# A change to a kernel

A Trainium2 kernel in Tile for eight cores. Each change is traced through the code before it is run; then its result is given, and at the end why.

## The inputs

From the reference program:

~~~python
kernel_name = 'mk_hybrid_d1_jaxref_r8_4b864a'
~~~

The reference program's inputs, by name, type and shape, before any split over the cores:

~~~text
L0_attn_a_hidden_states: bfloat16 [32, 256, 128]
L0_attn_a_Wq: bfloat16 [128, 128]
L0_attn_a_bq: bfloat16 [128]
L0_attn_a_Wk: bfloat16 [128, 128]
L0_attn_a_bk: bfloat16 [128]
L0_attn_a_Wv: bfloat16 [128, 128]
L0_attn_a_bv: bfloat16 [128]
L0_attn_a_rel_bias: bfloat16 [32, 16]
L0_attn_b_qkv_proj: bfloat16 [384, 128]
L0_attn_b_qkv_bias: bfloat16 [384]
L0_attn_b_out_proj: bfloat16 [128, 128]
L0_attn_b_out_bias: bfloat16 [128]
L0_ffn_sg: bfloat16 [352, 128]
L0_ffn_su: bfloat16 [352, 128]
L0_ffn_sd: bfloat16 [128, 352]
L0_ffn_rg: bfloat16 [7, 352, 128]
L0_ffn_ru: bfloat16 [7, 352, 128]
L0_ffn_rd: bfloat16 [7, 128, 352]
L0_ffn_wr: bfloat16 [7, 128]
L0_ffn_rb: bfloat16 [7]
~~~

## The kernel

This version passes the check below. Parts that the changes do not touch are left out, as marked.

~~~python
import numpy as np
import ml_dtypes
import concourse.bass as bass
import concourse.tile as tile
from concourse import mybir
from contextlib import ExitStack
BF = mybir.dt.bfloat16
F16 = mybir.dt.float16
F32 = mybir.dt.float32
ACT = mybir.ActivationFunctionType
ALU = mybir.AluOpType
AX = mybir.AxisListType
PSUM = bass.MemoryType.PSUM
SCALE = 8.0 ** -0.5
GROUPS = [list(range(8))]
# ... lines 16 to 28 left out
def _const_table():
# ... lines 30 to 33 left out
    def add(name, arr):
        nonlocal pos
        full = np.zeros((128, arr.shape[1]), np.float32)
        full[:arr.shape[0]] = arr
        cols[name] = (pos, pos + arr.shape[1])
        pos += arr.shape[1]
        parts.append(full)
# ... lines 41 to 55 left out
def kernel(tc, ins, outs):
    nc = tc.nc
    out = outs[0]
    I = {k.replace("L0_", ""): v for k, v in ins.items()}
    with ExitStack() as es:
        cp = es.enter_context(tc.tile_pool(name="const", bufs=1))
        wp = es.enter_context(tc.tile_pool(name="work", bufs=2))
        sp = es.enter_context(tc.tile_pool(name="small", bufs=4))
        tiles = {}
        def T(name, shape, dt):
            if name not in tiles:
                tiles[name] = cp.tile(shape, dt, name=name)
            return tiles[name]
        xin = I["attn_a_hidden_states"]
        x_bf = T("x_bf", [128, 2, 2, 2, 128], BF)
        cst, col = _const_table()
        cdram = nc.inline_tensor(cst.astype(np.float16), name="ctab")
        idram = nc.inline_tensor(np.eye(128).astype(ml_dtypes.bfloat16), name="itab")
        ctab = T("ctab_sb", [128, cst.shape[1]], F16)
        identb = T("identb", [128, 128], BF)
        relb = T("relb", [128, 16], BF)
        nc.gpsimd.memset(relb[:], 0.0)
        wqkv = T("wqkv", [128, 3, 128], BF)
        bqk = T("bqk", [128, 2], BF)
        bv_bc = T("bv_bc", [128, 128], BF)
        rb_bc = T("rb_bc", [128, 7], BF)
# ... lines 82 to 98 left out
        nc.gpsimd.dma_start(out=rb_bc[:], in_=I["ffn_rb"].rearrange("(o h) -> o h", o=1).broadcast_to([128, 7]))
        nc.gpsimd.dma_start(out=bo_bc[:], in_=I["attn_b_out_bias"].rearrange("(o h) -> o h", o=1).broadcast_to([128, 128]))
        def C(name, rows=128):
            a, b = col[name]
            return ctab[0:rows, a:b]
        ident, flip, onehot, onesB, hones = C("ident"), C("flip"), C("onehot", 32), C("onesB"), C("hones")
# ... lines 105 to 122 stand in the diff
        uT = T("uT", [128, 8, 352], BF)
        wbT = T("wbT", [128, 384], BF)
        woT = T("woT", [128, 128], BF)
        dnat = T("dnat", [128, 22, 128], BF)
        dT = T("dT", [128, 22, 128], BF)
        def load_weights(after):
            L = []
            tr = lambda o, i: L.append(nc.sync.dma_start_transpose(out=o, in_=i))
            ld = lambda o, i: L.append(nc.sync.dma_start(out=o, in_=i))
            R = I["ffn_rd"]
            S = I["ffn_sd"]
            ld(wr_n[:], I["ffn_wr"][:, :])
            tr(gT[:, 0:1, :], I["ffn_sg"][:, :])
            tr(gT[:, 1:8, :].rearrange("h e i -> h (e i)").unsqueeze(1), I["ffn_rg"].rearrange("e i h -> (e i) h"))
            tr(uT[:, 0:1, :], I["ffn_su"][:, :])
            tr(uT[:, 1:8, :].rearrange("h e i -> h (e i)").unsqueeze(1), I["ffn_ru"].rearrange("e i h -> (e i) h"))
            ld(dnat[:, 0:2, :].rearrange("p a b -> p (a b)"), S[:, 0:256])
            ld(dnat[:, 2:16, :].rearrange("p (e c) i -> p e (c i)", c=2), R[:, :, 0:256].rearrange("e h i -> h e i"))
            ld(dnat[:, 16:20, 64:128], R[0:7:2, :, 256:320].rearrange("e h i -> h e i"))
            ld(dnat[:, 17:20, 0:64], R[1:7:2, :, 256:320].rearrange("e h i -> h e i"))
            ld(dnat[:, 16, 0:64], S[:, 256:320])
            for k in range(1, 4):
                ld(dnat[:, 20:22, 32 * k:32 * k + 32], R[k - 1:7:4, :, 320:352].rearrange("e h i -> h e i"))
            ld(dnat[:, 20, 0:32], S[:, 320:352])
            ld(dnat[:, 21, 0:32], R[3, :, 320:352])
            tr(wbT[:].unsqueeze(1), I["attn_b_qkv_proj"][:, :])
            tr(woT[:].unsqueeze(1), I["attn_b_out_proj"][:, :])
            ld(bbn[:], I["attn_b_qkv_bias"].rearrange("(i c) -> i c", c=3))
            for x in L:
                if after is not None:
                    order(x, after)
        def order(later, earlier):
            tc.add_manual_dep(later.ins, earlier.ins.name, mybir.DependencyInfo(mybir.DependencyClass.NoSync, mybir.DependencyReason.DATA),
                              reason="queue order")
        bbn = T("bbn", [128, 3], BF)
# ... lines 158 to 176 stand in the diff
            st = sp.tile([128, n, 6], F32, name="ln_st", tag=f"ln_st{n}")
            mv = sp.tile([128, n, 2], F32, name="ln_mv", tag=f"ln_mv{n}")
            rs = sp.tile([128, n], F32, name="ln_rs", tag=f"ln_rs{n}")
            ve = sp.tile([128, n], F32, name="ln_ve", tag=f"ln_ve{n}")
            for i in range(n):
                nc.vector.bn_stats(out=st[:, i, :], in_=src(tiles[i]))
            for i in range(n):
                nc.vector.bn_aggr(out=mv[:, i, :], in_=st[:, i, :])
            nc.vector.tensor_scalar_add(out=ve[:], in0=mv[:, :, 1], scalar1=1e-5)
            pw = nc.gpsimd.tensor_tensor(out=rs[:], in0=ve[:], in1=negh[:, 0:n], op=ALU.pow)
            yield pw
            yield None
            for i in range(n):
                (eng or nc.vector).tensor_scalar(out=dst[:, tiles[i], :], in0=src(tiles[i]), scalar1=mv[:, i, 0:1], scalar2=rs[:, i:i + 1],
                                                 op0=ALU.subtract, op1=ALU.mult)
            yield None
        def ffn_prep(which, hf, t0, nt, xsrc, ready, pm, nd, by_dma=False):
            N = nt * 128
            xnt = wp.tile([128, nt, 128], F16, name="xnt", tag=f"xnt{nt}")
            src = lambda i: xsrc[:, hf * 4 + t0 + i, :]
            for pr in range(nt // 2):
                while not ready(t0 // 2 + pr):
# ... lines 199 to 204 stand in the diff
            yield
            xT = wp.tile([128, N], F16, name="xT", tag=f"xT{nt}")
            nc.vector.tensor_copy(out=xT[:], in_=pt[:].rearrange("p a b -> p (a b)"))
# ... lines 208 to 216 stand in the diff
            nc.vector.tensor_tensor(out=lg[:, :, 0:7], in0=pl[:], in1=rb_f[:].unsqueeze(1).broadcast_to([128, nt, 7]), op=ALU.add)
            mx = sp.tile([128, nt, 8], F32, name="mx", tag=f"mx{nt}")
            for t in range(nt):
                nc.vector.max(out=mx[:, t, :], in_=lg[:, t, :])
            df = sp.tile([128, nt], F32, name="df", tag=f"df{nt}")
            nc.vector.tensor_tensor(out=df[:], in0=mx[:, :, 0], in1=mx[:, :, 1], op=ALU.subtract)
            th = sp.tile([128, nt], F32, name="th", tag=f"th{nt}")
            nc.scalar.activation(out=th[:], in_=df[:], func=ACT.Tanh, scale=0.5)
            k1 = sp.tile([128, nt, 8], F32, name="k1", tag=f"k1{nt}")
            nc.vector.tensor_tensor(out=k1[:], in0=lg[:], in1=mx[:, :, 0:1].broadcast_to([128, nt, 8]), op=ALU.is_ge)
# ... lines 227 to 232 stand in the diff
            nc.vector.tensor_tensor(out=k2[:], in0=k2[:], in1=w2[:].unsqueeze(2).broadcast_to([128, nt, 8]), op=ALU.mult)
# ... lines 234 to 239 stand in the diff
                    nc.tensor.transpose(pw[:, t, :], wc[:, t, :], ident)
                yield
                wT = wp.tile([8, N], F16, name="wT8", tag="wT8")
                nc.vector.tensor_copy(out=wT[:], in_=pw[:].rearrange("p a b -> p (a b)"))
                wd = nc.dram_tensor(f"wd{which}{hf}{int(len(drams))}", [8, N], F16)
                drams.append(wd)
# ... lines 246 to 250 left out
                for i in range(7):
                    nc.gpsimd.tensor_tensor(out=xw[:, i + 1, :], in0=xT[:], in1=wb[:, i, :], op=ALU.mult)
                st[which, hf, t0][2][0] = 7
                return
            wt = wtp[which][hf][:, t0:t0 + nt]
            nc.vector.tensor_tensor(out=wt.rearrange("p t (r k) -> p t k r", r=4)[:, :, 0:2, :],
# ... lines 257 to 262 stand in the diff
            yield
            wT = wp.tile([128, N], F16, name="wT", tag=f"wT{nt}")
            nc.vector.tensor_copy(out=wT[:], in_=pw[:].rearrange("p a b -> p (a b)"))
            pbs = {}
            def bcast(i):
                r, k = i % 4, i // 4
# ... lines 269 to 275 stand in the diff
                    bcast(i + 1)
                if i < nd:
                    nc.vector.tensor_tensor(out=xw[:, i + 1, :], in0=xT[:], in1=pbs[i][:], op=ALU.mult)
                else:
                    wb = wp.tile([128, N], F16, name="wb", tag=f"wb{nt}")
                    nc.scalar.copy(out=wb[:], in_=pbs[i][:])
                    nc.gpsimd.tensor_tensor(out=xw[:, i + 1, :], in0=xT[:], in1=wb[:], op=ALU.mult)
                st[which, hf, t0][2][0] = i + 1
                yield
        CHUNKS = [0, 1, 2, 3, 4, 5, 16, 6, 7, 17, 8, 9, 20, 10, 11, 18, 12, 13, 14, 15, 19, 21]
        def up(dst, w, ci, xs):
            if ci < 16:
                nc.tensor.matmul(dst, lhsT=w[:, ci // 2, ci % 2 * 128:ci % 2 * 128 + 128], rhs=xs(ci // 2))
                return
            n, e0, i0 = (2, 2 * (ci - 16), 256) if ci < 20 else (4, 4 * (ci - 20), 320)
# ... lines 291 to 297 stand in the diff
            acc = ps.tile([128, nt, 128], F32, name="acc", tag="acc")
            pend = []
            top = lambda ci: ci // 2 if ci < 16 else 2 * (ci - 16) + 1 if ci < 20 else 4 * (ci - 20) + 3
            def down(ci, hh):
                for t in range(nt):
                    nc.tensor.matmul(acc[:, t, :], lhsT=hh[:, t * 128:(t + 1) * 128], rhs=dT[:, ci, :],
                                     start=(ci == CHUNKS[0] and t == 0), stop=True, skip_group_check=True)
            for ci in CHUNKS:
                bg(0)
                while have[0] < top(ci):
                    bg(2)
                x = ps.tile([128, 2, 512], F32, name="gu", tag="x")
# ... lines 310 to 320 stand in the diff
                else:
                    nc.vector.tensor_tensor(out=hh[:], in0=sg[:], in1=u, op=ALU.mult)
# ... lines 323 to 328 stand in the diff
            nc.vector.tensor_tensor(out=dst, in0=acc[:], in1=xsrc[:, hf * 4 + t0:hf * 4 + t0 + nt, :], op=ALU.add)
        xn = T("xn", [128, 2, 2, 2, 128], F16)
        xres = T("xres", [128, 2, 4, 128], F32)
# ... lines 332 to 401 stand in the diff
                o = 0
                for s in srcs:
                    n = s.shape[0]
                    nc.tensor.transpose(pw[:, o:o + n], s, identb[0:n, 0:n])
                    o += n
# ... lines 407 to 414 stand in the diff
                for i, (bp, r, j) in enumerate(grp):
                    h = 4 * r + j
                    if bp not in pvt:
                        pvt[bp] = [psM.tile([128, 2, 16, 9], F32, name="pvo", tag="acc"), 0]
                    o, cnt = pvt[bp]
                    for bb in range(2):
                        for kc in range(2):
                            c0 = bb * 256 + (1 - kc) * 128
                            v = Vx[:, bp, bb, h, :] if hf == 1 and kc == 0 and not safe else Vt[:, bp, kc, bb, h, :]
                            nc.tensor.matmul(o[:, bb, h, :], lhsT=pt_[:, i, c0:c0 + 128], rhs=v,
                                             start=(cnt == 0 and bb == 0 and kc == 0), stop=True, skip_group_check=True)
                    pvt[bp][1] += 1
                    if pvt[bp][1] == 16:
                        rc = sp.tile([128, 2, 16], F32, name="rc", tag="rc")
                        nc.vector.reciprocal(out=rc[:], in_=o[:, :, :, 8])
                        at = wp.tile([128, 2, 16, 8], F32, name="at", tag="at")
                        nc.vector.tensor_tensor(out=at[:], in0=o[:, :, :, 0:8],
                                                in1=rc[:].unsqueeze(3).broadcast_to([128, 2, 16, 8]), op=ALU.mult)
                        nc.vector.tensor_tensor(out=x1[:, hf * 4 + 2 * bp:hf * 4 + 2 * bp + 2, :], in0=at[:].rearrange("p a h d -> p a (h d)"),
                                                in1=xres[:, hf, 2 * bp:2 * bp + 2, :], op=ALU.add)
                        x1_ready.add((hf, bp))
            prev = None
            for grp in groups:
                n = len(grp)
                pT = wp.tile([128, 2, 512], BF, name="pT", tag="pT", bufs=3)
                if not safe:
                    sc = psM.tile([128, 2, 512], F32, name="sc", tag="x")
# ... lines 442 to 477 stand in the diff
                            nc.tensor.matmul(sq[:, hf, :], lhsT=toep[:, r, j, :], rhs=flip, start=False, stop=True, skip_group_check=True)
                            nm = sp.tile([128, 1], F32, name="nm", tag="nm")
                            nc.vector.tensor_reduce(out=nm[:], in_=sq[:], axis=AX.XY, op=ALU.max)
                            nc.vector.tensor_scalar_mul(out=nm[:], in0=nm[:], scalar1=-1.0)
                            pq_ = wp.tile([128, 2, 128], BF, name="pq_", tag="pq_")
                            nc.scalar.activation(out=pq_[:], in_=sq[:], func=ACT.Exp, bias=nm[:])
                            pp = psM.tile([128, 2, 128], BF, name="pp", tag="m")
                            for kc in range(2):
# ... lines 486 to 493 stand in the diff
                inc = cc.remote_dma_broadcast_einops(x2r[hf][:], x2s[hf][:], remote_sem=recv, rearrange="R (S p) t f -> S (R p) t f")
                cc.wait_inc(recv, inc, acquire=[x2r[hf][:]])
        def attn_b(hf, safe, psM, extra):
            mt = lambda shape, dt, name: psM.tile(shape, dt, name=name, tag="m")
# ... lines 498 to 503 stand in the diff
            yield
# ... lines 505 to 510 stand in the diff
            Xm = wp.tile([128, 4, 32, 16], F16, name="Xm", tag="Xm")
            pk = mt([128, 512], F32, "pkb")
            nc.tensor.matmul(pk[:], lhsT=wbT[:, 1:384:3], rhs=xbT[:])
            pq = mt([128, 512], F32, "pqb")
            nc.tensor.matmul(pq[:], lhsT=wbT[:, 0:384:3], rhs=xbT[:])
            yield
            nc.scalar.activation(out=f2(Kb[:]), in_=pk[:], func=ACT.Identity, bias=bbf[:, 1:2])
# ... lines 518 to 524 stand in the diff
                                     start=(i == 0), stop=True, skip_group_check=True)
            for j in range(4):
                nc.vector.tensor_scalar_mul(out=Xm[:, j], in0=(QTb if safe else Kb)[:], scalar1=maskJ[:, j:j + 1])
                if j == 1:
# ... lines 529 to 533 left out
            def scores(rr):
# ... lines 535 to 541 left out
                for n in range(16):
                    for r in rr:
                        rs = slice(32 * r, 32 * r + 32)
                        nc.tensor.matmul(sr[r][:, :, n], lhsT=XmV[rs, :, n], rhs=(Kb if safe else QTb)[rs, :, n],
                                         tile_position=(32 * r, 0), start=(n == 0), stop=True, skip_group_check=True)
            def exps(rr):
                for r in rr:
# ... lines 549 to 552 left out
                    sv = sr[r].rearrange("p m n -> p n m")
                    nc.vector.tensor_reduce(out=mx_[:], in_=sv, axis=AX.X, op=ALU.max)
                    e1 = wp.tile([128, 16, 32], F32, name="e1", tag="e1")
                    nc.vector.tensor_tensor(out=e1[:], in0=sv, in1=mx_[:].unsqueeze(2).broadcast_to([128, 16, 32]), op=ALU.subtract)
                    e2 = wp.tile([128, 16, 32], BF, name="e2", tag="e2")
                    nc.scalar.activation(out=e2[:], in_=e1[:], func=ACT.Exp)
                    e3 = wp.tile([128, 16, 32], BF, name="e3", tag="e3")
# ... lines 560 to 566 stand in the diff
                vb(1)
                yield
                exps([0, 1])
                vb(2)
                vb(3)
                yield
                scores([2, 3])
                yield
                exps([2, 3])
            else:
# ... lines 577 to 592 stand in the diff
                for r in range(4):
                    for nn in range(4):
                        nc.tensor.matmul(po_[t // 2][32 * nn:32 * nn + 32, t % 2, r, :], lhsT=PT[:, r, :, 4 * t + nn], rhs=Vbd[hf][:, 4 * t + nn, r, :],
                                         tile_position=(0, 32 * nn), start=(t % 2 == 0 and r == 0), stop=True, skip_group_check=True)
# ... lines 597 to 608 left out
            pt = mt([128, 4, 128], F16, "ptO")
# ... lines 610 to 616 left out
            px = mt([128, 4, 128], F32, "px")
            for i in range(4):
                nc.tensor.matmul(px[:, i, :], lhsT=outT[:, i * 128:(i + 1) * 128], rhs=woT[:])
            yield
# ... lines 621 to 643 stand in the diff
            nc.tensor.matmul(pbo[:], lhsT=bbn[:, 2:3].broadcast_to([128, 128]), rhs=woT[:])
            yield
            nc.vector.tensor_tensor(out=bot[:], in0=pbo[:], in1=bo_bc[:], op=ALU.add)
            yield
        def forward(safe):
            k = int(safe)
# ... lines 650 to 652 left out
            queue = []
            def bg(n=1):
                for _ in range(n):
                    while queue:
                        try:
                            next(queue[0])
                            break
                        except StopIteration:
                            queue.pop(0)
# ... lines 662 to 720 stand in the diff
~~~

## The check

Each version is built for the chip and then run in the instruction-level simulator with its race detector on. The run must end, and the outputs must be finite and agree with the reference within bounds. A version can fail by a data race, a semaphore race, a deadlock, NaN or inf, wrong values, a read of memory that it has not written, or a refusal by the build. The simulator fills memory that was never written with NaN and refuses most reads of bytes that still belong to an earlier tile. Tile gives a tile its slot at its first write; tiles of one tag take their slots in the order in which the code first writes them, while other ready work may be reordered; a deadlock over slots is found when the kernel is built. The race detector takes semaphore waits and drains, with what follows from them, as order. Queue order serves between TensorE's matmuls and transposes, except in the row-tile case below; on another engine it does not order a compute instruction's write after an earlier compute instruction's read, whatever the distance. It also counts as data races, when nothing orders them, two engines on one PSUM bank and 32-partition quadrant, reads included; two matmuls from different row tiles of one tiling mode into one bank and quadrant; and two Pool instructions in which different Q7 cores both read or both write the same 16 partitions, the cores being counted from each operand's start partition. A wait on an engine's compute instruction covers its earlier compute instructions. Most reads of SBUF or PSUM bytes last written under another tensor's name are refused, padding included.

## Change 1, to the kernel above

~~~diff
--- before.py
+++ after.py
@@ -105,18 +105,13 @@
         oh31, ohc = C("oh31", 32), C("ohc", 32)
         sel = C("sel").rearrange("p (k c) -> p k c", k=2)
         bqkf = T("bqkf", [128, 2], F32)
-        nc.vector.tensor_copy(out=bqkf[:], in_=bqk[:])
         maskJ = T("maskJ", [128, 4], F32)
-        nc.vector.tensor_copy(out=maskJ[:], in_=C("maskJ"))
+        maskH = T("maskH", [128, 16], F32)
         rb_f = T("rb_f", [128, 7], F32)
-        nc.gpsimd.tensor_copy(out=rb_f[:], in_=rb_bc[:])
         negh = T("negh", [128, 8], F32)
         nc.gpsimd.memset(negh[:], -0.5)
         toep = T("toep", [128, 4, 4, 128], F16)
         toc = T("toc", [128, 4, 4, 32], F16)
-        nc.gpsimd.memset(toc[:], 0.0)
-        toz = T("toz", [128, 32], F16)
-        nc.gpsimd.memset(toz[:], 0.0)
         ec = T("ec", [128, 16], F32)
         Vx = T("Vx", [128, 2, 2, 16, 9], F16)
         gT = T("gT", [128, 8, 352], BF)
@@ -158,19 +153,25 @@
         won = T("won", [128, 128], BF)
         wrT = T("wrT", [128, 7], BF)
         Vt = T("Vt", [128, 2, 2, 2, 16, 9], F16)
-        nc.gpsimd.memset(Vt[:, :, :, :, :, 8:9], 1.0)
         drams = []
         wtp = [[T(f"wtp{a}{b}", [128, 4, 128], F16) for b in range(2)] for a in range(2)]
         Vbd = [T(f"Vbd{a}", [128, 16, 4, 36], F16) for a in range(2)]
         bnd = T("bnd", [128, 4, 2, 16], BF)
         def bound(ps, tag, q, k, c):
+            sqs = []
+            for i, src in enumerate((q, k)):
+                sq = wp.tile([128, 512], BF, name="sq", tag="sq", bufs=4)
+                nc.gpsimd.tensor_tensor(out=sq[:], in0=src, in1=src, op=ALU.mult)
+                sqs.append(sq)
+            for _ in range(8):
+                yield
             pn = ps.tile([128, 2, 4, 16], F32, name="pn", tag=tag)
-            for i, src in enumerate((q, k)):
-                sq = wp.tile([128, 512], BF, name="sq", tag="sq")
-                nc.gpsimd.tensor_tensor(out=sq[:], in0=src, in1=src, op=ALU.mult)
+            for i, sq in enumerate(sqs):
                 for t in range(4):
                     nc.tensor.matmul(pn[:, i, t, :], lhsT=sq[:, t * 128:(t + 1) * 128], rhs=hones, start=(i == 0 and t == 0), stop=True,
                                      skip_group_check=True)
+            yield
+            yield
             nc.vector.tensor_reduce(out=bnd[:, c], in_=pn[:].rearrange("p a t h -> p a h t"), axis=AX.X, op=ALU.max)
         def ln_steps(src, tiles, dst, eng=None):
             n = len(tiles)
@@ -199,6 +200,8 @@
                     yield
                 for _ in ln_steps(src, [2 * pr, 2 * pr + 1], xnt):
                     yield
+            yield
+            yield
             pt = pm.tile([128, nt, 128], F16, name="ptf", tag="m")
             for t in range(nt):
                 nc.tensor.transpose(pt[:, t, :], xnt[:, t, :], ident)
@@ -208,9 +211,11 @@
             xw = wp.tile([128, 8, N], F16, name="xw", tag=f"xw{nt}")
             st[which, hf, t0] = (xT, xw, [0])
             yield
+            yield
             pl = pm.tile([128, nt, 7], F32, name="pl", tag="m")
             for t in range(nt):
                 nc.tensor.matmul(pl[:, t, :], lhsT=xT[:, t * 128:(t + 1) * 128], rhs=wrT[:], start=(t == 0), stop=True, skip_group_check=True)
+            yield
             yield
             lg = sp.tile([128, nt, 8], F32, name="lg", tag=f"lg{nt}")
             nc.vector.memset(lg[:, :, 7:8], -1e30)
@@ -227,6 +232,7 @@
             k2 = sp.tile([128, nt, 8], F32, name="k2", tag=f"k2{nt}")
             nc.vector.tensor_tensor(out=k2[:], in0=lg[:], in1=mx[:, :, 1:2].broadcast_to([128, nt, 8]), op=ALU.is_ge)
             yield
+            yield
             w2 = sp.tile([128, nt], F32, name="w2", tag=f"w2{nt}")
             nc.vector.tensor_scalar(out=w2[:], in0=th[:], scalar1=-0.5, scalar2=0.5, op0=ALU.mult, op1=ALU.add)
             nc.vector.tensor_tensor(out=k1[:], in0=k1[:], in1=th[:].unsqueeze(2).broadcast_to([128, nt, 8]), op=ALU.mult)
@@ -234,6 +240,7 @@
             if by_dma:
                 wc = sp.tile([128, nt, 8], F16, name="wc", tag=f"wc{nt}")
                 nc.vector.tensor_tensor(out=wc[:], in0=k1[:], in1=k2[:], op=ALU.add)
+                yield
                 yield
                 pw = pm.tile([8, nt, 128], F16, name="pwT", tag="m")
                 for t in range(nt):
@@ -257,6 +264,7 @@
                                     in0=k1[:].rearrange("p t (k r) -> p t k r", k=2),
                                     in1=k2[:].rearrange("p t (k r) -> p t k r", k=2), op=ALU.add)
             yield
+            yield
             pw = pm.tile([128, nt, 128], F16, name="pwT", tag="m")
             for t in range(nt):
                 nc.tensor.transpose(pw[:, t, :], wt[:, t, :], ident)
@@ -269,7 +277,9 @@
                 pbs[i] = pm.tile([128, N], F32, name="pb", tag="m")
                 nc.tensor.matmul(pbs[i][:], lhsT=sel[32 * r:32 * r + 32, k, :], rhs=wT[32 * r:32 * r + 32, :], tile_position=(32 * r, 0))
             yield
+            yield
             bcast(0)
+            yield
             yield
             for i in range(7):
                 if i < 6:
@@ -291,7 +301,7 @@
             m = 128 // n
             for k in range(n):
                 nc.tensor.matmul(dst[m * k:m * k + m, :], lhsT=w[:, e0 + k, i0:i0 + m], rhs=xs(e0 + k), tile_position=(0, m * k))
-        def ffn_half(which, hf, t0, nt, xsrc, dst, ps, bg):
+        def ffn_half(which, hf, t0, nt, xsrc, dst, ps, bg, carry, off):
             xT, xw, have = st[which, hf, t0]
             N = nt * 128
             xu = lambda e: xT[:] if e == 0 else xw[:, e, :]
@@ -310,11 +320,13 @@
                 g, u = x[:, 0, 0:N], x[:, 1, 0:N]
                 up(g, gT, ci, lambda e: xT[:])
                 up(u, uT, ci, xu)
+                while carry:
+                    carry.pop()()
                 sg = wp.tile([128, N], F16, name="sg", tag=f"sg{nt}", bufs=4)
                 nc.scalar.activation(out=sg[:], in_=g, func=ACT.Silu)
                 bg(1)
                 hh = wp.tile([128, N], F16, name="hh", tag=f"hh{nt}", bufs=6)
-                if CHUNKS.index(ci) % 5 == 3:
+                if off and CHUNKS.index(ci) % 5 == 3:
                     ub = wp.tile([128, N], F16, name="ub", tag=f"ub{nt}")
                     nc.scalar.copy(out=ub[:], in_=u)
                     nc.gpsimd.tensor_tensor(out=hh[:], in0=sg[:], in1=ub[:], op=ALU.mult)
@@ -323,6 +335,7 @@
                 pend.append((ci, hh))
                 if len(pend) > 3:
                     down(*pend.pop(0))
+                bg(3)
             while pend:
                 bg(2)
                 down(*pend.pop(0))
@@ -332,70 +345,114 @@
         x1 = T("x1", [128, 8, 128], F32)
         xnT = T("xnT", [128, 2, 512], F16)
         QT = T("QT", [128, 2, 2, 2, 128], F16)
-        Km = T("Km", [128, 4, 2, 2, 2, 128], F16)
+        Km = T("Km", [128, 16, 2, 2, 2, 128], F16)
         x2s = [T(f"x2s{h}", [128, 4, 128], F32) for h in range(2)]
         x2r = [T(f"x2r{h}", [128, 4, 128], F32) for h in range(2)]
         x3 = T("x3", [128, 8, 128], F32)
-        y = T("y", [128, 2, 4, 128], BF)
+        y = [T(f"y{h}", [128, 4, 128], BF) for h in range(2)]
         bot = T("bot", [128, 128], F32)
         bbf = T("bbf", [128, 3], F32)
-        gath = nc.dram_tensor("gath", [32, 256, 128], BF)
+        gaths = [nc.dram_tensor(f"gath{h}", [32, 128, 128], BF) for h in range(2)]
         f2 = lambda a: a.rearrange("p a b -> p (a b)")
         jobs = [(wrT[:], [wr_n[:]])]
         for c0 in range(0, 22, 8):
             c1 = min(22, c0 + 8)
             jobs.append((dT[:, c0:c1, :].rearrange("p a b -> p (a b)"), [dnat[:, i, :] for i in range(c0, c1)]))
-        with tc.tile_pool(name="ps0", bufs=2, space=PSUM) as ps0:
-            for c in range(4):
-                pf = ps0.tile([128, 32, 16], F32, name="pf", tag="t")
-                for q in range(32):
-                    nc.tensor.matmul(pf[:, q, :], lhsT=onehot[:, c * 32 + q:c * 32 + q + 128], rhs=relb[0:32], start=(q == 0), stop=True,
-                                     skip_group_check=True)
-                nc.scalar.copy(out=toep[:, :, :, c * 32:c * 32 + 32].rearrange("p r j q -> p q (r j)"), in_=pf[:])
-            pf = ps0.tile([32, 32, 16], F32, name="pfc", tag="t")
+        pool = es.enter_context(tc.tile_pool(name="psum", bufs=2, space=PSUM))
+        bufs = {"m": 2, "acc": 2, "x": 2}
+        class Ps:
+            def tile(self, shape, dt, name, tag):
+                return pool.tile(shape, dt, name=name, tag=tag, bufs=bufs[tag])
+        ps = Ps()
+        kbs = [T(f"kb{bp}", [128, 512], F16) for bp in range(2)]
+        def toep_block(c):
+            pf = ps.tile([128, 32, 16], F32, "pf", "m")
+            for q in range(32):
+                nc.tensor.matmul(pf[:, q, :], lhsT=onehot[:, c * 32 + q:c * 32 + q + 128], rhs=relb[0:32], start=(q == 0), stop=True,
+                                 skip_group_check=True)
+            nc.scalar.copy(out=toep[:, :, :, c * 32:c * 32 + 32].rearrange("p r j q -> p q (r j)"), in_=pf[:])
+        def ln_pair(bp):
+            xv = x_bf[:, bp].rearrange("p a b f -> p (a b) f")
+            for _ in zip(*(ln_steps(lambda i: xv[:, i, :], pr, xn[:, bp].rearrange("p a b f -> p (a b) f")) for pr in ([0, 1], [2, 3]))):
+                yield
+        def x_transposed(bp):
+            pt = ps.tile([128, 512], F16, "pt", "acc")
+            for t in range(4):
+                nc.tensor.transpose(pt[:, t * 128:(t + 1) * 128], xn[:, bp, t // 2, t % 2, :], ident)
+            yield
+            nc.vector.tensor_copy(out=xnT[:, bp, :], in_=pt[:])
+        def project(bp, tag):
+            pk = ps.tile([128, 512], F32, "pk", tag)
+            nc.tensor.matmul(pk[:], lhsT=wqkv[:, 1, :], rhs=xnT[:, bp, :])
+            yield
+            nc.scalar.activation(out=kbs[bp][:], in_=pk[:], func=ACT.Identity, bias=bqkf[:, 1:2])
+            pq = ps.tile([128, 512], F32, "pq", tag)
+            nc.tensor.matmul(pq[:], lhsT=wqkv[:, 0, :], rhs=xnT[:, bp, :])
+            yield
+            qv = QT[:, bp].rearrange("p a b f -> p (a b f)")
+            nc.vector.tensor_scalar(out=qv, in0=pq[:], scalar1=bqkf[:, 0:1], scalar2=SCALE, op0=ALU.add, op1=ALU.mult)
+            pv = ps.tile([128, 512], F32, "pvv", tag)
+            for t in range(4):
+                nc.tensor.matmul(pv[:, t * 128:(t + 1) * 128], lhsT=xnT[:, bp, t * 128:(t + 1) * 128], rhs=wqkv[:, 2, :])
+            yield
+            nc.scalar.copy(out=Vt[:, bp, :, :, :, 0:8].rearrange("p a b h d -> p (a b) h d"), in_=pv[:].rearrange("p (t h d) -> p t h d", t=4, h=16))
+            yield
+            nc.vector.tensor_tensor(out=Vx[:, bp], in0=Vt[:, bp, 0], in1=ec[:].unsqueeze(1).unsqueeze(3).broadcast_to([128, 2, 16, 9]),
+                                    op=ALU.mult)
+        def mask_keys(bp, h):
+            nc.vector.tensor_scalar_mul(out=Km[:, h, bp].rearrange("p a b f -> p (a b f)"), in0=kbs[bp][:], scalar1=maskH[:, h:h + 1])
+        def run(gen):
+            for _ in gen:
+                pass
+        def first_pair():
+            run(ln_pair(0))
+            nc.vector.tensor_copy(out=bqkf[:], in_=bqk[:])
+            nc.vector.tensor_copy(out=maskH[:], in_=hones)
+            nc.gpsimd.memset(toc[:], 0.0)
+            nc.gpsimd.memset(Vt[:, :, :, :, :, 8:9], 1.0)
+            for c in range(3):
+                toep_block(c)
+            run(x_transposed(0))
+            toep_block(3)
+            pf = ps.tile([32, 32, 16], F32, "pfc", "m")
             for q in range(32):
                 nc.tensor.matmul(pf[:, q, :], lhsT=ohc[:, q:q + 32], rhs=relb[0:32], start=(q == 0), stop=True, skip_group_check=True)
-            nc.scalar.copy(out=toc[0:32].rearrange("p r j q -> p q (r j)"), in_=pf[:])
-            pe = ps0.tile([128, 16], F32, name="pe", tag="t")
+            pe = ps.tile([128, 16], F32, "pe", "m")
             nc.tensor.matmul(pe[:], lhsT=oh31, rhs=relb[0:32])
-            nc.scalar.activation(out=ec[:], in_=pe[:], func=ACT.Exp)
-            kbs = []
-            last_pow = None
-            for bp in range(2):
-                xv = x_bf[:, bp].rearrange("p a b f -> p (a b) f")
-                for pw in zip(*(ln_steps(lambda i: xv[:, i, :], pr, xn[:, bp].rearrange("p a b f -> p (a b) f")) for pr in ([0, 1], [2, 3]))):
-                    last_pow = pw[1] or last_pow
-                pt = ps0.tile([128, 512], F16, name="pt", tag="a")
-                for t in range(4):
-                    nc.tensor.transpose(pt[:, t * 128:(t + 1) * 128], xn[:, bp, t // 2, t % 2, :], ident)
-                nc.vector.tensor_copy(out=xnT[:, bp, :], in_=pt[:])
-                pk = ps0.tile([128, 512], F32, name="pk", tag="b")
-                nc.tensor.matmul(pk[:], lhsT=wqkv[:, 1, :], rhs=xnT[:, bp, :])
-                kb = wp.tile([128, 512], F16, name="kb", tag="kb")
-                nc.scalar.activation(out=kb[:], in_=pk[:], func=ACT.Identity, bias=bqkf[:, 1:2])
-                pq = ps0.tile([128, 512], F32, name="pq", tag="b")
-                nc.tensor.matmul(pq[:], lhsT=wqkv[:, 0, :], rhs=xnT[:, bp, :])
-                qv = QT[:, bp].rearrange("p a b f -> p (a b f)")
-                nc.vector.tensor_scalar(out=qv, in0=pq[:], scalar1=bqkf[:, 0:1], scalar2=SCALE, op0=ALU.add, op1=ALU.mult)
-                for j in range(4):
-                    nc.vector.tensor_scalar_mul(out=Km[:, j, bp].rearrange("p a b f -> p (a b f)"), in0=kb[:], scalar1=maskJ[:, j:j + 1])
-                pv = ps0.tile([128, 512], F32, name="pvv", tag="b")
-                for t in range(4):
-                    nc.tensor.matmul(pv[:, t * 128:(t + 1) * 128], lhsT=xnT[:, bp, t * 128:(t + 1) * 128], rhs=wqkv[:, 2, :])
-                nc.scalar.copy(out=Vt[:, bp, :, :, :, 0:8].rearrange("p a b h d -> p (a b) h d"), in_=pv[:].rearrange("p (t h d) -> p t h d", t=4, h=16))
-                kbs.append(kb)
-                nc.vector.tensor_tensor(out=Vx[:, bp], in0=Vt[:, bp, 0], in1=ec[:].unsqueeze(1).unsqueeze(3).broadcast_to([128, 2, 16, 9]),
-                                        op=ALU.mult)
-            load_weights(None)
+            for i, _ in enumerate(project(0, "x")):
+                if i == 1:
+                    for h in range(2):
+                        mask_keys(0, h)
+                if i == 2:
+                    nc.scalar.copy(out=toc[0:32].rearrange("p r j q -> p q (r j)"), in_=pf[:])
+                    nc.scalar.activation(out=ec[:], in_=pe[:], func=ACT.Exp)
+        def second_pair():
+            yield from ln_pair(1)
+            yield
+            yield
+            yield from x_transposed(1)
+            yield
+            yield
+            yield from project(1, "m")
+            yield
+            for h in range(2):
+                mask_keys(1, h)
+            nc.vector.tensor_copy(out=maskJ[:], in_=C("maskJ"))
+            nc.gpsimd.tensor_copy(out=rb_f[:], in_=rb_bc[:])
             for hf in range(2):
                 for b in range(4):
-                    order(nc.gpsimd.tensor_tensor(out=xres[:, hf, b, :], in0=x_bf[:, b // 2, hf, b % 2, :], in1=bv_bc[:], op=ALU.add), last_pow)
+                    nc.gpsimd.tensor_tensor(out=xres[:, hf, b, :], in0=x_bf[:, b // 2, hf, b % 2, :], in1=bv_bc[:], op=ALU.add)
+                yield
             for a in range(2):
                 for b in range(2):
-                    order(nc.gpsimd.memset(wtp[a][b][:], 0.0), last_pow)
-                order(nc.gpsimd.memset(Vbd[a][:], 0.0), last_pow)
+                    nc.gpsimd.memset(wtp[a][b][:], 0.0)
+            yield
+        def clear_values():
+            for a in range(2):
+                nc.gpsimd.memset(Vbd[a][:], 0.0)
                 for j in range(4):
                     nc.gpsimd.memset(Vbd[a][32 * j:32 * j + 32, :, :, 32 + j:33 + j], 1.0)
+                yield
         def weight_jobs(pm):
             for dst, srcs in jobs:
                 pw = pm.tile([128, 1024], BF, name="pw", tag="m")
@@ -407,8 +464,8 @@
                 yield
                 nc.vector.tensor_copy(out=dst, in_=pw[:, 0:o])
                 yield
-        def attn_a(hf, safe, psM):
-            banks = [(bp, r, j) for bp in range(2) for j in range(4) for r in range(4)]
+        def attn_a(hf, safe, psM, carry):
+            banks = [(bp, r, j) for bp in range(2) for r in range(4) for j in range(4)]
             groups = [banks[i:i + 2] for i in range(0, 32, 2)]
             pvt = {}
             def emit_pv(grp, pt_):
@@ -442,36 +499,43 @@
                     for u in range(4):
                         bb, kc = u // 2, 1 - u % 2
                         for i, (bp, r, j) in enumerate(grp):
-                            rs = slice(32 * r, 32 * r + 32)
-                            nc.tensor.matmul(sc[:, i, u * 128:u * 128 + 128], lhsT=Km[rs, j, bp, kc, bb, :], rhs=QT[rs, bp, hf, bb, :],
-                                             start=(u == 0), stop=False, tile_position=(32 * r, 0), skip_group_check=True)
+                            nc.tensor.matmul(sc[:, i, u * 128:u * 128 + 128], lhsT=Km[:, 4 * r + j, bp, kc, bb, :], rhs=QT[:, bp, hf, bb, :],
+                                             start=(u == 0), stop=False, skip_group_check=True)
                     for i, (bp, r, j) in enumerate(grp):
                         sv = sc[:, i, :].rearrange("p (b c) -> p b c", b=2)
-                        if True:
-                            corner = toc[:, r, j, :] if hf == 1 else toz[:]
-                            nc.tensor.matmul(sv[:, :, 128:160] if hf == 1 else sv[:, :, 0:32], lhsT=flip, rhs=corner.unsqueeze(1).broadcast_to([128, 2, 32]),
+                        if hf == 1:
+                            nc.tensor.matmul(sv[:, :, 128:160], lhsT=flip, rhs=toc[:, r, j, :].unsqueeze(1).broadcast_to([128, 2, 32]),
                                              start=False, stop=False, skip_group_check=True)
                         c0 = 128 * (1 - hf)
                         nc.tensor.matmul(sv[:, :, c0:c0 + 128], lhsT=flip, rhs=toep[:, r, j, :].unsqueeze(1).broadcast_to([128, 2, 128]),
                                          start=False, stop=True, skip_group_check=True)
                     nc.scalar.activation(out=pT[:, 0:n, :], in_=sc[:, 0:n, :], func=ACT.Exp)
+                    if hf == 0:
+                        for bp, r, j in groups[min(groups.index(grp) + 1, 15)]:
+                            h = 4 * r + j
+                            if h >= 2:
+                                mask_keys(bp, h)
                     yield
+                    while carry:
+                        carry.pop()()
                     if prev is not None:
                         emit_pv(*prev)
+                    yield
                 else:
                     yield
+                    while carry:
+                        carry.pop()()
                     if prev is not None:
                         emit_pv(*prev)
                     for i, (bp, r, j) in enumerate(grp):
-                        rs = slice(32 * r, 32 * r + 32)
                         for bb in range(2):
                             sq = psM.tile([128, 2, 128], F32, name="sq_", tag="m")
                             for kc in range(2):
-                                nc.tensor.matmul(sq[:, kc, :], lhsT=QT[rs, bp, hf, bb, :], rhs=Km[rs, j, bp, kc, bb, :],
-                                                 start=(kc == 0), stop=False, tile_position=(32 * r, 0), skip_group_check=True)
+                                nc.tensor.matmul(sq[:, kc, :], lhsT=QT[:, bp, hf, bb, :], rhs=Km[:, 4 * r + j, bp, kc, bb, :],
+                                                 start=(kc == 0), stop=False, skip_group_check=True)
                             if hf == 1:
                                 h = 4 * r + j
-                                nc.tensor.matmul(sq[0:32, 0, :], lhsT=toc[:, r, j, :], rhs=flip, start=False, stop=False, tile_position=(0, 0),
+                                nc.tensor.matmul(sq[0:32, 0, :], lhsT=toc[:, r, j, :], rhs=flip, start=False, stop=False,
                                                  skip_group_check=True)
                                 nc.tensor.matmul(sq[:, 0, :], lhsT=C("oh31"), rhs=relb[:, h:h + 1].broadcast_to([128, 128]), start=False, stop=False,
                                                  skip_group_check=True)
@@ -486,8 +550,7 @@
                                 nc.tensor.transpose(pp[:, 1 - kc, :], pq_[:, kc, :], identb[:])
                             nc.vector.tensor_copy(out=pT[:, i, bb * 256:bb * 256 + 256], in_=pp[:].rearrange("p a b -> p (a b)"))
                 prev = (grp, pT)
-            yield
-            emit_pv(*prev)
+            carry.append(lambda: emit_pv(*prev))
         def all_to_all(hf):
             with tc.collective(replica_groups=GROUPS, shared_outs=[x2r[hf][:]], sems=1) as cc:
                 (recv,) = cc.sems
@@ -498,6 +561,7 @@
             xb = wp.tile([128, 4, 128], F16, name="xb", tag="xnt")
             for _ in ln_steps(lambda i: x2r[hf][:, i, :], [0, 1, 2, 3], xb):
                 yield
+            yield
             ptb = mt([128, 4, 128], F16, "ptb")
             for t in range(4):
                 nc.tensor.transpose(ptb[:, t, :], xb[:, t, :], ident)
@@ -505,6 +569,7 @@
             xbT = wp.tile([128, 512], F16, name="xbT", tag="xbT")
             nc.vector.tensor_copy(out=xbT[:], in_=f2(ptb[:]))
             xbn = xbT[:].rearrange("h (l n) -> h l n", n=16)
+            yield
             yield
             QTb = wp.tile([128, 32, 16], F16, name="QTb", tag="QTb")
             Kb = wp.tile([128, 32, 16], F16, name="Kb", tag="Kb")
@@ -518,7 +583,7 @@
             nc.vector.tensor_scalar(out=f2(QTb[:]), in0=pq[:], scalar1=bbf[:, 0:1], scalar2=SCALE, op0=ALU.add, op1=ALU.mult)
             yield
             wv = wbT[:, 2:384:3].rearrange("e (r j d) -> e j r d", r=4, j=4)
-            pv = mt([128, 16, 4, 8], F32, "pvb")
+            pv = psM.tile([128, 16, 4, 8], F32, name="pvb", tag="acc")
             for i in range(16):
                 for j in range(4):
                     nc.tensor.matmul(pv[32 * j:32 * j + 32, i], lhsT=xbn[:, :, i], rhs=wv[:, j], tile_position=(0, 32 * j),
@@ -560,7 +625,7 @@
                     for n in range(16):
                         nc.vector.transpose(out=e3[:, n, :], in_=e2[:, n, :])
                     nc.vector.tensor_copy(out=PT[:, r].rearrange("p l n -> p n l"), in_=e3[:])
-            vb = lambda j: nc.scalar.copy(out=Vbd[hf][32 * j:32 * j + 32, :, :, 8 * j:8 * j + 8], in_=pv[32 * j:32 * j + 32])
+            vb = lambda j: (nc.scalar.copy if j < 2 else nc.vector.tensor_copy)(out=Vbd[hf][32 * j:32 * j + 32, :, :, 8 * j:8 * j + 8], in_=pv[32 * j:32 * j + 32])
             if extra is None:
                 scores([0, 1])
                 vb(0)
@@ -577,16 +642,20 @@
                 vb(0)
                 vb(1)
                 yield
-                vb(2)
-                vb(3)
                 scores([0, 1, 2, 3])
                 exps([0, 1, 2, 3])
-            yield
+                yield
+                vb(2)
+                yield
+                vb(3)
+            yield
+            bounds = []
             if not safe:
-                bound(psM, "m", f2(QTb[:]), f2(Kb[:]), 2 + hf)
+                bounds.append(bound(psM, "m", f2(QTb[:]), f2(Kb[:]), 2 + hf))
             x2b = wp.tile([128, 4, 128], F32, name="x2b", tag="x2b")
             for t in range(4):
                 nc.gpsimd.tensor_tensor(out=x2b[:, t, :], in0=x2r[hf][:, t, :], in1=bot[:], op=ALU.add)
+            yield
             yield
             po_ = [mt([128, 2, 4, 36], F32, "pob") for _ in range(2)]
             for t in range(4):
@@ -621,23 +690,26 @@
             nc.vector.tensor_tensor(out=x3[:, hf * 4:hf * 4 + 4, :], in0=px[:], in1=x2b[:], op=ALU.add)
             x3_ready.add(hf)
             yield
+            for b_ in bounds:
+                later.append(b_)
         def gather_out(hf):
-            gv = gath[:, :, :].rearrange("(t b) (h r p) f -> h b t r p f", b=4, h=2, r=8)
-            with tc.collective(replica_groups=GROUPS, shared_outs=[gath[:, hf * 128:hf * 128 + 128, :]], sems=4) as cc:
+            gath = gaths[hf]
+            gv = gath[:, :, :].rearrange("(t b) (r p) f -> b t r p f", b=4, r=8)
+            rows = lambda q: gath[:, :, :].rearrange("(t b) n f -> b t n f", b=4)[q]
+            with tc.collective(replica_groups=GROUPS, shared_outs=[gath[:, :, :]], sems=4) as cc:
                 for q in range(4):
-                    inc = cc.remote_dma_broadcast_einops(gv[hf, q], y[:, hf, q, :], remote_sem=cc.sems[q], repeat="R (t p) f -> S t R p f",
+                    inc = cc.remote_dma_broadcast_einops(gv[q], y[hf][:, q, :], remote_sem=cc.sems[q], repeat="R (t p) f -> S t R p f",
                                                          sizes={"t": 8, "p": 16})
-                    rows = lambda a: a.rearrange("(t b) (h n) f -> b h t n f", b=4, h=2)[q, hf]
-                    cc.wait_inc(cc.sems[q], inc, acquire=[rows(gath[:, :, :])])
+                    cc.wait_inc(cc.sems[q], inc, acquire=[rows(q)])
             for q in range(4):
-                rows = lambda a: a.rearrange("(t b) (h n) f -> b h t n f", b=4, h=2)[q, hf]
-                nc.sync.dma_start(out=rows(out[:, :, :]), in_=rows(gath[:, :, :]))
+                nc.sync.dma_start(out=out[:, :, :].rearrange("(t b) (h n) f -> b h t n f", b=4, h=2)[q, hf], in_=rows(q))
         st = {}
+        later = []
         x1_ready = set()
         x3_ready = set()
         def late_consts(psM):
             for bp in range(2):
-                bound(psM, "m", QT[:, bp].rearrange("p a b f -> p (a b f)"), kbs[bp][:], bp)
+                yield from bound(psM, "m", QT[:, bp].rearrange("p a b f -> p (a b f)"), kbs[bp][:], bp)
                 yield
             nc.vector.tensor_copy(out=bbf[:], in_=bbn[:])
             pbo = psM.tile([128, 128], F32, name="pbo", tag="m")
@@ -662,59 +734,56 @@
             def add(gen):
                 queue.append(gen)
                 return gen
-            bufs = {"m": 2, "acc": 2, "x": 2}
-            with tc.tile_pool(name=f"psM{k}", bufs=2, space=PSUM) as pool:
-                class Ps:
-                    def tile(self, shape, dt, name, tag):
-                        return pool.tile(shape, dt, name=name, tag=tag, bufs=bufs[tag])
-                ps = Ps()
-                def ffn(which, hf, t0, nt, xsrc, dst, hops, delay=0):
-                    while (which, hf, t0) not in st:
+            def ffn(which, hf, t0, nt, xsrc, dst, hops, delay=0, off=False):
+                while (which, hf, t0) not in st:
+                    bg()
+                count = [0]
+                def slot(i):
+                    if i == 0:
+                        count[0] += 1
+                    if i == 2:
                         bg()
-                    count = [0]
-                    def slot(i):
-                        if i == 0:
-                            count[0] += 1
-                        if i == 2:
-                            bg()
-                        elif count[0] > delay:
-                            bg(hops[i])
-                    ffn_half(which, hf, t0, nt, xsrc, dst, ps, slot)
-                def attn(gen, n):
-                    for _ in gen:
-                        bg(n)
-                x1r = lambda hf: (lambda pr: (hf, pr) in x1_ready)
-                x3r = lambda hf: (lambda pr: hf in x3_ready)
-                def warm(n):
-                    x = ps.tile([128, 2, 512], F32, "warm", "x")
-                    for i in range(n):
-                        nc.tensor.matmul(x[:, i % 2, :], lhsT=ident, rhs=ctab[:, 0:512])
-                if not safe:
-                    warm(30)
-                    add(weight_jobs(ps))
-                    add(late_consts(ps))
-                attn(attn_a(0, safe, ps), 1)
-                p = ffn_prep(0, 0, 0, 4, x1, x1r(0), ps, 7)
-                add(p)
-                add(ffn_prep(0, 1, 0, 4, x1, x1r(1), ps, 3, by_dma=True))
-                attn(attn_a(1, safe, ps), 2)
-                ffn(0, 0, 0, 4, x1, x2s[0][:], (1, 0))
-                while queue:
-                    bg()
-                all_to_all(0)
-                add(attn_b(0, safe, ps, lambda sh, dt, nm: ps.tile(sh, dt, nm, "x")))
-                add(ffn_prep(1, 0, 0, 4, x3, x3r(0), ps, 3))
-                ffn(0, 1, 0, 4, x1, x2s[1][:], (1, 1), 4)
-                all_to_all(1)
-                while (1, 0, 0) not in st:
-                    bg()
-                add(attn_b(1, safe, ps, lambda sh, dt, nm: ps.tile(sh, dt, nm, "x")))
-                add(ffn_prep(1, 1, 0, 4, x3, x3r(1), ps, 3, by_dma=True))
-                ffn(1, 0, 0, 4, x3, y[:, 0], (1, 1))
-                while queue:
-                    bg()
-                gather_out(0)
-                ffn(1, 1, 0, 4, x3, y[:, 1], (1, 0))
-                gather_out(1)
+                    elif count[0] > delay:
+                        bg(hops[min(i, 2)])
+                ffn_half(which, hf, t0, nt, xsrc, dst, ps, slot, carry, off)
+            def attn(gen, n):
+                for _ in gen:
+                    bg(n)
+            x1r = lambda hf: (lambda pr: (hf, pr) in x1_ready)
+            x3r = lambda hf: (lambda pr: hf in x3_ready)
+            extra = lambda sh, dt, nm: ps.tile(sh, dt, nm, "x")
+            carry = []
+            later.clear()
+            if not safe:
+                first_pair()
+                add(second_pair())
+                load_weights(None)
+                add(late_consts(ps))
+                add(clear_values())
+                add(weight_jobs(ps))
+            attn(attn_a(0, safe, ps, carry), 1)
+            queue.insert(0, ffn_prep(0, 0, 0, 4, x1, x1r(0), ps, 7)) if safe else add(ffn_prep(0, 0, 0, 4, x1, x1r(0), ps, 7))
+            add(ffn_prep(0, 1, 0, 4, x1, x1r(1), ps, 3, by_dma=True))
+            attn(attn_a(1, safe, ps, carry), 1)
+            ffn(0, 0, 0, 4, x1, x2s[0][:], (1, 1, 1))
+            while queue:
+                bg()
+            all_to_all(0)
+            add(attn_b(0, safe, ps, extra))
+            add(ffn_prep(1, 0, 0, 4, x3, x3r(0), ps, 3))
+            ffn(0, 1, 0, 4, x1, x2s[1][:], (1, 1, 1), 4, True)
+            all_to_all(1)
+            while (1, 0, 0) not in st:
+                bg()
+            add(attn_b(1, safe, ps, extra))
+            add(ffn_prep(1, 1, 0, 4, x3, x3r(1), ps, 3, by_dma=True))
+            ffn(1, 0, 0, 4, x3, y[0][:], (1, 1, 1), 4, True)
+            while queue:
+                bg()
+            for g in later:
+                add(g)
+            gather_out(0)
+            ffn(1, 1, 0, 4, x3, y[1][:], (1, 0, 0))
+            gather_out(1)
         with tc.manual_schedule(engines={mybir.EngineType.PE, mybir.EngineType.Activation, mybir.EngineType.DVE}):
             forward(False)
~~~

### Trace

1. The hunks in order.
 - Constants: `bqkf`, `maskJ`, `rb_f` writes move, `maskH` [128,16] F32 is new, `toz` goes, and the `toc` and `Vt` memsets move.
 - `bound` becomes a generator; `sq` has bufs=4; `pn` is held over two yields.
 - `ffn_prep` gains yields.
 - `ffn_half` gains `carry`, `off` and `bg(3)`.
 - `Km` grows from 4 to 16 heads, `y` and `gath` split per half, and `kb` moves to the constants as `kb0`, `kb1`.
 - One PSUM pool with tags m, acc, x replaces `ps0` and `psM`.
 - `first_pair`, `second_pair` and `clear_values` replace the prologue.
 - `attn_a` drops its row tiles and defers its last `emit_pv`.
 - `attn_b` puts `pvb` in acc, moves two `vb` to DVE, and defers its bounds to `later`.
 - `gather_out` indexes per half; `forward` is reordered.

2. PSUM space. m 2 × 1 bank, acc 2 × 1, x 2 × 2 ([128,2,512] F32 is 4 KiB) is 8 banks of 8. It fits exactly.

3. `first_pair` slots. `pf` blocks rotate through m, each freed by its ACT copy. `pfc` and `pe` then hold both m slots while `project(0, "x")` uses x. Its third tile `pvv` needs the slot of `pk`, freed by the `kbs` activation. At i=2 ACT copies `toc` and computes `ec`; `Vx` reads `ec` two resumptions later. Nothing waits in a circle.

4. Is bp=1 written before `attn_a(0)` reads it? Banks run bp, r, j, so groups 0–7 are bp 0, and group 8 comes after 2 × 8 = 16 `bg` steps. Steps of `second_pair`: 1–3 `ln_pair`, 4–5 bare, 6 transposes, 7 `xnT` copy, 8 bare, 9 `pk`, 10 `kbs[1]` and `pq`, 11 `QT` and `pvv`, 12 `Vt`, 13 `Vx`, 14 `mask_keys(1, 0..1)` and `xres` half 0. 14 ≤ 16 closes it. `xres` is read when `pvt[bp][1] == 16`, after step 17.

5. Are all `Km` heads written first? Group g masks the heads of g+1 with h >= 2: group 0 writes 2 and 3, group 7 looks at bp 1 heads 0, 1 (done at step 14), group 14 writes 14, 15, and group 15 repeats its own. The mask is `hones`, one column per head; its contents are left out. With 8 dims per head, partition 32r+8j+d belongs to head 4r+j, which is what the slices imply. The K=128 product then equals the former row-tile product. Removing the `toz` matmul removes an addition of zero; `start=(u == 0)` still opens each bank.

6. `carry`. The lambda of `attn_a(0)` closes over its own `prev` and `pvt`, and runs in the first group of `attn_a(1)`; that of `attn_a(1)` runs in the first chunk of `ffn(0, 0)`. The only job needing half 1's second pair is `ffn_prep(0, 1, ...)`, which yields until ready. `pvo` holds one acc slot and the FFN `acc` is first written three chunks later. No circular wait.

7. Queue length. `second_pair` 16, `late_consts` 24, `clear_values` 2, `weight_jobs` 8 is 50 steps of the 64 in two attentions, ahead of the first prep. So `wrT`, `dT`, `rb_f` and `wtp` precede their readers. `load_weights(None)` is traced before them.

8. Deferred bounds. Each needs 11 resumptions; the end of the first shares a `bg` with the start of the second, so `bnd` column 3 is written at step 21. `ffn(1, 1)` gives 22 from `bg(0)` and 3 from `pend`. `QTb` and `Kb` default to two slots and are live twice. This closes.

9. `attn_b`. `pvb` takes one acc slot beside the FFN's one. `vb(2)` and `vb(3)` on DVE start at partitions 64 and 96 in PSUM and SBUF, legal for VectorE. `clear_values` fills `Vbd` earlier.

10. `gather_out`. `gv[q]` is t r p f on [32,128,128] with r=8, p=16; `rows(q)` is t n f, as is the slice of `out`. The four waits each acquire their own rows.

11. SBUF space. `Km` is 16·8·128·2 = 32768 bytes against 8192, and `sq` doubles by 2048. The Trainium skill's SBUF page gives about 208 KiB (212992 bytes) per partition after the descriptor scratch. Constants in bytes: `x_bf` 2048, `ctab` at least 1956, `identb`/`relb`/`wqkv`/biases about 1700, `toep` 4096, `toc` 1024, `Vx` 1152, `gT`+`uT` 11264, `dnat`+`dT` 11264, `wbT`+`woT` 1024, `won`/`wr_n`/small about 600, `Vt` 2304, `wtp` 4096, `Vbd` 9216, `bnd` 256, `xn` 2048, `xres` 4096, `x1` 4096, `xnT`+`QT` 4096, `Km` 32768, `x2s`+`x2r` 8192, `x3` 4096, `y` 2048, `bot` 512, `kb` 2048: about 116000.

12. Work pool, slots included, the tiles of the `safe` branches (`pq_`, `e1`, `e2`, `e3`) counted too: two `xnt` tags 4096, `xT` 2048, `xw` 16384, `wT8` 2048, `wT` 2048, `wb` 2048, `ub` 2048, `sg` 4096, `hh` 6144, `sq` 4096, `pT` 6144, `at` 2048, `pq_` 1024, `xbT` 2048, `QTb`+`Kb` 4096, `Xm` 8192, `e1` 4096, `e2`+`e3` 4096, `x2b` 4096: 80896. The small pool is about 5000. Running total: about 201900, leaving about 11000.

13. Does the rest fit? Three tiles have left-out allocations but printed uses. The DMA branch reads `wb[:, i, :]` for seven i against `xT` of 512: 7168 bytes for one slot at two bytes. `PT[:, r]` takes a 16 × 32 block for four r: 4096 for one slot. `outT` has 512 columns: 1024. Even with one slot each this is 12288, giving about 214200, over about 208 KiB. With two slots, the pool's default, it is about 226500. Before the change the same sum was about 26600 lower, under the limit either way. Sharing of tags in left-out lines could absorb this, so the excess is likely, not certain.

14. Weighing. The ordering, slot, step-count and index checks close. The riskiest new access otherwise is group 8's read of `Km` and `QT` for bp 1, closed by step 14 of `second_pair`. The one open fault is space: twelve more heads in `Km` push the printed and implied SBUF sum past what remains per partition, and the build would meet it before anything runs. The forecast is a refusal for space, with real doubt because three allocations are left out.

Verdict before the run: the build refuses it (chance of passing: 45 in 100).

### Result

The version passed the check.

## Why change 1 passed

A near version read memory that it had not written, or went out of bounds:

~~~text
concourse.bass_interp.WorkerFailure: Worker process crashed during simulation: 1 (exit code 1), 2 (exit code 1), 3 (exit code 1), 4 (exit code 1), 5 (exit code 1), 6 (exit code 1), 7 (exit code 1), 8 (exit code 1)
Worker 1 raised RuntimeError: Attempt to read data for sbuf tensor kb0_174 (id: 56) accessed memory that's uninitialized
(The other workers' errors are in this exception's `raised`, and on stderr.)
~~~

From that version to this one:

~~~diff
--- before.py
+++ after.py
@@ -421,5 +421,5 @@
             nc.tensor.matmul(pe[:], lhsT=oh31, rhs=relb[0:32])
             for i, _ in enumerate(project(0, "x")):
-                if i == 0:
+                if i == 1:
                     for h in range(2):
                         mask_keys(0, h)
~~~

The place that could most easily have broken is the first masking of keys in `first_pair`. `mask_keys(0, h)` reads `kbs[0]`, the constant tile `kb0`, which is written only by the `nc.scalar.activation(out=kbs[bp][:], ...)` in `project`. That activation stands after the first `yield`, which follows the `pk` matmul. So trip i=0 of the loop has issued only the matmul; trip i=1 has issued the activation and the `pq` matmul. With `if i == 1:` the write is traced before the read, and Tile, which records dependencies from the accesses as traced, makes DVE wait for ScalarE.

The near version had `if i == 0:`. Its masks were traced ahead of the only write, so no read-after-write dependency existed, and the simulator stopped on `kb0_174` as uninitialized. The message names the tile, not the instruction; `mask_keys(0, 0)` is likely the reader, since every other read of `kb0` comes later. The rule comes from the code and the message.

The other mask operand, `maskH`, is copied earlier in `first_pair`. For bp 1, `second_pair` runs `project(1, "m")` to its end before `mask_keys(1, h)`, at resumption 14 of the 16 before group 8. The pass shows that the printed space fits the builder; it settles nothing about the chip.

The trace in hindsight. Step 13 went wrong. The printed tiles came to about 201900 bytes, under about 208 KiB, with 9216 for `pq_`, `e1`, `e2` and `e3`, which stand only in the `safe` branches that `forward(False)` does not trace; the excess came with adding `wb[:, i, :]`, `PT[:, r]` and `outT` as separate slots. Their uses give sizes, but not tags, buffer counts or sharing, so no total could be formed, and "likely" was not earned. The build accepted the kernel; the sum had counted `safe` tiles that `forward(False)` never allocates. The sums of steps 11 and 12 recount to 116000 and 80896.

Step 3 followed `project(0, "x")` for slots and for `toc` and `ec` at i=2, but passed over `if i == 1:` and `mask_keys(0, h)`. Step 4 counted the order only for bp 1. Counting the yields of `project` would have shown that trip 1 is the first after the write of `kb0`, and that this condition is the line the version depends on.

To carry over. When a change drives a generator by its yield index, count which writes precede each yield before accepting a read placed at that index. A space total that depends on tiles whose tags and buffer counts cannot be established should not carry a forecast.
